# A change to a kernel

A Trainium2 kernel in Tile for eight cores. Each change is traced through the code before it is run; then its result is given, and at the end why.

## The inputs

From the reference program:

~~~python
kernel_name = 'mk_seq_postln_d1_jaxref_r8_38d937'
~~~

The reference program's inputs, by name, type and shape, before any split over the cores:

~~~text
L0_attn_u: bfloat16 [4, 1024, 128]
L0_attn_W_in: bfloat16 [256, 128]
L0_attn_log_lambda: bfloat16 [256]
L0_attn_W_out: bfloat16 [128, 256]
L0_attn_D: bfloat16 [128]
L0_ffn_ln1_w: bfloat16 [128]
L0_ffn_ln2_w: bfloat16 [128]
L0_ffn_Wq: bfloat16 [128, 128]
L0_ffn_bq: bfloat16 [128]
L0_ffn_Wk: bfloat16 [128, 32]
L0_ffn_bk: bfloat16 [32]
L0_ffn_Wv: bfloat16 [128, 32]
L0_ffn_bv: bfloat16 [32]
L0_ffn_qn_w: bfloat16 [8]
L0_ffn_kn_w: bfloat16 [8]
L0_ffn_Wg: bfloat16 [8, 8]
L0_ffn_bg: bfloat16 [8]
L0_ffn_Wo: bfloat16 [128, 128]
L0_ffn_bo: bfloat16 [128]
L0_ffn_Wr: bfloat16 [128, 8]
L0_ffn_br: bfloat16 [8]
L0_ffn_W1: bfloat16 [8, 128, 512]
L0_ffn_b1: bfloat16 [8, 512]
L0_ffn_W2: bfloat16 [8, 256, 128]
L0_ffn_b2: bfloat16 [8, 128]
~~~

## The kernel

This version passes the check below.

~~~python
import numpy as np
import ml_dtypes
import concourse.bass as bass
from concourse import mybir
BF = mybir.dt.bfloat16
F32 = mybir.dt.float32
I32 = mybir.dt.int32
ACTF = mybir.ActivationFunctionType
ALU = mybir.AluOpType
P = 128
NEG = -1.0e30
LIM = 60.0
LIM_BITS = int(np.float32((LIM / 8.0 ** 0.5) ** 0.5).view(np.int32))
def input_shard_spec():
    return {"L0_attn_u": (("core_a", "core_b"), None, None)}
def _tables():
    inv_freq = 1.0 / 10000.0 ** (np.arange(0, 8, 2, dtype=np.float64) / 8.0)
    rope = np.zeros((2, P, 4, 2, 3, 8), np.float32)
    p = np.arange(P)
    for par in range(2):
        for c in range(4):
            toks = [128 * (2 * c + p // 64) + 64 * par + p % 64]
            for b in range(2):
                half = np.where(p < 64, par, 1 - par)
                toks.append(128 * (2 * c + b) + 64 * half + p % 64)
            for h in range(3):
                f = toks[h][:, None] * inv_freq[None, :]
                rope[par, :, c, 0, h, :] = np.concatenate([np.cos(f), np.cos(f)], 1)
                rope[par, :, c, 1, h, :] = np.concatenate([-np.sin(f), np.sin(f)], 1)
    kmask = np.zeros((2, P, 1), np.float32)
    kmask[0, 64:] = 1.0
    bdmask = (p[:, None] // 8 == p[None, :] // 8).astype(np.float32)
    rep = (np.arange(8)[:, None] == p[None, :] % 8).astype(np.float32)
    return rope, kmask, bdmask, rep
def kernel(tc, ins, outs):
    nc = tc.nc
    bf = ml_dtypes.bfloat16
    rope_np, kmask_np, bd_np, rep_np = _tables()
    rk_np = np.concatenate([rope_np.reshape(2, P, 192), kmask_np], 2)
    rope_d = nc.inline_tensor(rk_np.astype(bf), "rope_c")
    bd_d = nc.inline_tensor(bd_np.astype(bf), "bd_c")
    rep_d = nc.inline_tensor(rep_np.astype(bf), "rep_c")
    u, W_in, ll, W_out, D = (ins["L0_attn_" + n] for n in ("u", "W_in", "log_lambda", "W_out", "D"))
    (ln1_w, ln2_w, Wq, bq, Wk, bk, Wv, bv, qn_w, kn_w, Wg, bg, Wo, bo, Wr, br, W1, b1, W2, b2) = (
        ins["L0_ffn_" + n]
        for n in "ln1_w ln2_w Wq bq Wk bk Wv bv qn_w kn_w Wg bg Wo bo Wr br W1 b1 W2 b2".split()
    )
    out = outs[0]
    E_ = mybir.EngineType
    V, S, G, T = nc.vector, nc.scalar, nc.gpsimd, nc.tensor
    def col(ap):
        return ap[:].unsqueeze(1)
    def row(ap, n=P):
        return ap[:].partition_broadcast(n)
    with (
        tc.sbuf_pool(name="const", bufs=1) as cp,
        tc.sbuf_pool(name="work", bufs=2) as wp,
        tc.sbuf_pool(name="pt", bufs=4) as pp,
        tc.psum_pool(name="ps_s", bufs=2) as ps_s,
        tc.psum_pool(name="ps_a", bufs=1) as ps_a,
        tc.psum_pool(name="ps_m", bufs=3) as ps_m,
    ):
        def mm(o, l, r, start=True, stop=True, **k):
            return T.matmul(o, l, r, start=start, stop=stop, skip_group_check=True, **k)
        def psm(shape, dt=F32):
            return ps_m.tile(shape, dt, name="psm", tag="psm")
        def ct(shape, dt, name):
            return cp.tile(shape, dt, name=name)
        u_nat = ct([P, 8, P], BF, "u_nat")
        uv = u[0].rearrange("(b p) d -> p b d", p=P)
        win_nat = ct([P, 2, P], BF, "win_nat")
        wout_nat = ct([P, P, 2], BF, "wout_nat")
        llt = ct([P, 2], BF, "llt")
        Dt = ct([P, 1], BF, "Dt")
        l1 = ct([P, 2], BF, "l1")
        wqkv_n = ct([P, 192], BF, "wqkv_n")
        bqkv = ct([P, 192], BF, "bqkv")
        wqk = ct([P, 2, 8], BF, "wqk")
        rk = ct([P, 193], BF, "rk")
        sm8 = ct([8, 12], BF, "sm8")
        eyeb = ct([P, P], BF, "eyeb")
        eye = ct([P, P], F32, "eye")
        onec = ct([P, 1], BF, "onec")
        epsc = ct([P, 3], F32, "epsc")
        qpd = ct([P, 4, 4, 128], BF, "qpd")
        kpd = ct([P, 8, 128], BF, "kpd")
        vaug = ct([P, 8, 4, 9], BF, "vaug")
        lam = ct([P, 2], F32, "lam")
        oml = ct([P, 2], F32, "oml")
        el = ct([P, 2], F32, "el")
        winT = ct([P, 256], BF, "winT")
        uT = ct([P, 4, 2, 2, 64], BF, "uT")
        xs = [ct([P, 4, 2, 2, 64], BF, f"xs{h}") for h in range(2)]
        KT = ct([P, 8, 4, P], BF, "KT")
        Q4 = ct([P, 4, 4, P], BF, "Q4")
        x1b = ct([P, 4, P], F32, "x1b")
        x1s = ct([P, 4, P], F32, "x1s")
        rope = ct([P, 4, 2, 24, 8], BF, "rope")
        w8 = ct([P, 8], F32, "w8")
        woc = ct([P, 2, P], BF, "woc")
        wot = ct([P, 2, P], F32, "wot")
        wom = ct([P, 2], F32, "wom")
        Df = ct([P, 2], F32, "Df")
        dc = ct([P, P], BF, "dc")
        l1f = ct([P, 2], F32, "l1f")
        wqkv = ct([P, 192], BF, "wqkv")
        rep = ct([8, P], BF, "rep")
        bdm = ct([P, P], BF, "bdm")
        bo_b = ct([P, P], BF, "bo_b")
        wo_n = ct([P, P], BF, "wo_n")
        wr_n = ct([P, 8], BF, "wr_n")
        br_b = ct([P, 8], BF, "br_b")
        w1 = ct([P, 8, 512], BF, "w1")
        w2 = ct([P, 8, 2, P], BF, "w2")
        b1p = ct([16, 512], BF, "b1p")
        b2p = ct([16, P], BF, "b2p")
        one1 = ct([P, 1], F32, "one1")
        wmax = ct([1, 1], F32, "wmax")
        tri = ct([P, 2, P], F32, "tri")
        smax = ct([P, 4, 16], F32, "smax")
        wz = ct([P, 512], BF, "wz")
        wgr = ct([8, 16, 8], BF, "wgr")
        wgbd = ct([P, P], BF, "wgbd")
        bgn = ct([P, 1], F32, "bgn")
        wrf = ct([P, 8], F32, "wrf")
        gather = [ct([P, 8, P], BF, f"gather{c}") for c in range(4)]
        mine = [ct([P, P], BF, f"mine{c}") for c in range(4)]
        rkv = rk[:, 0:192].rearrange("p (c t h d) -> p c t h d", c=4, t=2, h=3)
        kpv = kpd[:].rearrange("p b (g r) -> p b g r", g=4)
        qpv = qpd[:].rearrange("p c j (g r) -> p c (j g) r", g=4)
        spar = nc.gpsimd.partition_id() % 2
        tpar = nc.tensor.partition_id() % 2
        tpar = nc.tensor.snap(tpar)
        toth = nc.tensor.snap(1 - tpar)
        def half(t, c, sel):
            return t[:, c, :, bass.ds(sel, 1), :]
        def loads():
            D_ = nc.sync.dma_start
            D_(out=u_nat[:, 0:2, :], in_=uv[:, 0:2, :])
            nc.scalar.dma_start(out=wqk[:, 1, :], in_=row(kn_w))
            D_(out=wqk[:, 0, :], in_=row(qn_w))
            nc.scalar.dma_start(out=llt[:], in_=ll[:].rearrange("(p h) -> p h", h=2))
            D_(out=win_nat[:], in_=W_in[:, :].rearrange("(p h) d -> p h d", h=2))
            S.preload_act_table_set("natural_log_exp_and_others")
            D_(out=wout_nat[:], in_=W_out[:, :].rearrange("d (p h) -> d p h", h=2))
            nc.gpsimd.dma_start(
                out=rk[:], in_=rope_d[bass.ds(spar, 1), :, :].rearrange("o p a -> (o p) a"),
            )
            G.memset(qpd[:, 2:4], 0.0)
            D_(out=Dt[:], in_=col(D))
            D_(out=u_nat[:, 2:4, :], in_=uv[:, 2:4, :])
            D_(out=wqkv_n[:, 0:128], in_=Wq[:, :])
            D_(out=wqkv_n[:, 128:160], in_=Wk[:, :])
            D_(out=wqkv_n[:, 160:192], in_=Wv[:, :])
            D_(out=l1[:, 0:1], in_=col(ln1_w))
            D_(out=u_nat[:, 4:6, :], in_=uv[:, 4:6, :])
            D_(out=bqkv[:, 0:128], in_=row(bq))
            D_(out=bqkv[:, 128:160], in_=row(bk))
            D_(out=bqkv[:, 160:192], in_=row(bv))
            D_(out=u_nat[:, 6:8, :], in_=uv[:, 6:8, :])
            D_(out=sm8[:, 2:3], in_=col(bg))
            D_(out=sm8[:, 3:11], in_=Wg[:, :])
            D_(out=rep[:], in_=rep_d[:, :])
            D_(out=bdm[:], in_=bd_d[:, :])
            D_(out=l1[:, 1:2], in_=col(ln2_w))
            D_(out=bo_b[:], in_=row(bo))
            D_(out=wo_n[:], in_=Wo[:, :])
            D_(out=wr_n[:], in_=Wr[:, :])
            D_(out=br_b[:], in_=row(br))
            D_(out=w1[:], in_=W1[:, :, :].rearrange("e d f -> d e f"))
            D_(out=w2[:], in_=W2[:, :, :].rearrange("e (h f) d -> f e h d", h=2))
            D_(out=b1p[0:8, :], in_=b1[:, :])
            D_(out=b2p[8:16, :], in_=b2[:, :])
        def expand_rope(c):
            for t in range(2):
                wr_ = wp.tile([P, 1, 8], F32, name="wr_")
                G.tensor_tensor(wr_[:, 0, :], rkv[:, c, t, 0, :], w8[:], ALU.mult)
                G.tensor_copy(rope[:, c, t, 0:16, :], wr_[:].to_broadcast([P, 16, 8]))
            for t in range(2):
                G.tensor_copy(
                    rope[:, c, t, 16:24, :].rearrange("p (b g) d -> p b g d", b=2),
                    rkv[:, c, t, 1:3, :].unsqueeze(2).to_broadcast([P, 2, 4, 8]),
                )
        heads = {}
        def head_in(c):
            pt = psm([P, 1024], BF)
            for b in range(2):
                T.transpose(pt[:, 128 * b : 128 * b + 128], u_nat[:, 2 * c + b, :], eyeb[:])
            S.activation(uT[:, c].rearrange("p a b c -> p (a b c)"), pt[:, 0:256], ACTF.Copy)
        def head_proj(c):
            heads[c] = psm([P, 2, 256]) if c > 1 else ps_s.tile([P, 2, 256], F32, name="hd", tag="sps")
            up = heads[c]
            for h in range(2):
                mm(up[:, h, :], winT[:, 128 * h : 128 * h + 128], uT[:, c].rearrange("p a b c -> p (a b c)"))
        def scan(c, h):
            up = heads[c]
            init = 0.0 if c == 0 else xs[h][:, c - 1, 1, 1, 63:64]
            V.tensor_tensor_scan(
                xs[h][:, c].rearrange("p a b c -> p (a b c)"),
                lam[:, h : h + 1].to_broadcast([P, 256]),
                up[:, h, :], init, ALU.mult, ALU.add,
            )
        def prep(c, lite=False):
            yield 1
            zc = psm([P, 512])
            zcv = zc[:, 0:256].rearrange("p (b s i) -> p b s i", b=2, s=2)
            sels = ((0, tpar), (1, toth))
            for s_, sel in sels:
                mm(zcv[:, :, s_, :], dc[:], half(uT, c, sel), start=(s_ == 0), stop=False)
                mm(zcv[:, :, s_, :], eyeb[:], half(uT, c, sel), start=False, stop=False)
            for h in range(2):
                for s_, sel in sels:
                    mm(zcv[:, :, s_, :], woc[:, h, :], half(xs[h], c, sel), start=False, stop=(h == 1))
            yield 1
            z32 = wp.tile([P, 2, 2, 64], F32, name="z32")
            zv = z32[:].rearrange("p a b c -> p (a b c)")
            if c < 2:
                S.activation(zv, zc[:, 0:256], ACTF.Copy)
            else:
                V.tensor_copy(zv, zc[:, 0:256])
            yield 0
            zof = wp.tile([P, 2, 64], F32, name="zof")
            zcb = wp.tile([P, 3, 2, 64], BF, name="zcb")
            zcv2 = zcb[:].rearrange("p k b i -> p k (b i)")
            zsq = wp.tile([P, 3, 2, 64], BF, name="zsq")
            zsv = zsq[:].rearrange("p k b i -> p k (b i)")
            V.tensor_copy(zcb[:, 0:2].rearrange("p k b i -> p (k b i)"), zv)
            if c < 2:
                S.activation(zsq[:, 0:2].rearrange("p k b i -> p (k b i)"), zv, ACTF.Square)
            else:
                V.tensor_tensor(zsq[:, 0:2].rearrange("p k b i -> p (k b i)"), zv, zv, ALU.mult)
            V.tensor_copy(zcb[:, 2], zcb[:, 0:2, 0, :])
            G.tensor_copy(zof[:], z32[:, :, 0, :])
            yield 1
            G.tensor_copy(zsq[:, 2], zsq[:, 0:2, 0, :])
            qk = zc
            st = zc[:, 256:259]
            zo = zc[:, 260:388]
            for b in range(2):
                mm(st[:, b : b + 1], zsv[:, b], onec[:])
            for b in range(2):
                o = qk[:, 128:256].rearrange("p (t b n) -> p b t n", t=2, b=2)[:, b]
                mm(o, zcv2[:, b], wqkv[:, 128:192].rearrange("p (t n) -> p t n", t=2))
            mm(qk[:, 0:128], zcv2[:, 2], wqkv[:, 0:128])
            mm(st[:, 2:3], zsv[:, 2], onec[:])
            yield 1
            vv = wp.tile([P, 4], F32, name="vv")
            S.activation(vv[:, 0:3], st, ACTF.Ln, scale=1.0 + 1e-6, bias=epsc[:, 0:1])
            av = wp.tile([P, 4], F32, name="av")
            S.activation(av[:, 0:3], vv[:, 0:3], ACTF.Exp, scale=-0.5)
            S.activation(vv[:, 3:4], st[:, 2:3], ACTF.Ln, bias=epsc[:, 1:2])
            S.activation(av[:, 3:4], vv[:, 3:4], ACTF.Exp, scale=-0.5)
            yield 0
            X = wp.tile([P, 192], BF, name="X")
            V.scalar_tensor_tensor(X[:, 0:128], qk[:, 0:128], av[:, 2:3], bqkv[:, 0:128], ALU.mult, ALU.add)
            for b in range(2):
                V.scalar_tensor_tensor(
                    X[:, 128 + 32 * b : 160 + 32 * b], qk[:, 128 + 32 * b : 160 + 32 * b], av[:, b : b + 1],
                    bqkv[:, 128:160], ALU.mult, ALU.add,
                )
            sq = wp.tile([P, 192], BF, name="sq")
            V.tensor_tensor(sq[:], X[:], X[:], ALU.mult)
            t1 = wp.tile([P, 192], BF, name="t1")
            V.tensor_tensor(t1[:], X[:], rope[:, c, 0].rearrange("p h d -> p (h d)"), ALU.mult)
            ss = wp.tile([P, 24], F32, name="ss")
            V.tensor_reduce(ss[:], sq[:].rearrange("p (h d) -> p h d", d=8), mybir.AxisListType.X, ALU.add)
            for b in range(2):
                V.scalar_tensor_tensor(
                    vaug[:, 2 * c + b, :, 0:8],
                    qk[:, 192 + 32 * b : 224 + 32 * b].rearrange("p (g d) -> p g d", d=8), av[:, b : b + 1],
                    bqkv[:, 160:192].rearrange("p (g d) -> p g d", d=8), ALU.mult, ALU.add,
                )
            yield 1
            if not lite:
                T.transpose(zo, zof[:].rearrange("p b i -> p (b i)"), eye[:])
            yield 1
            S.activation(ss[:], ss[:], ACTF.Ln, scale=1.0 / 8, bias=epsc[:, 2:3])
            rr = wp.tile([P, 24], F32, name="rr")
            S.activation(rr[:], ss[:], ACTF.Exp, scale=-0.5)
            t2 = wp.tile([P, 192], BF, name="t2")
            t2v = t2[:].rearrange("p (h a d) -> p h a d", a=2, d=4)
            Xv = X[:].rearrange("p (h a d) -> p h a d", a=2, d=4)
            rv = rope[:, c, 1].rearrange("p h (a d) -> p h a d", a=2)
            for a in range(2):
                V.tensor_tensor(t2v[:, :, a, :], Xv[:, :, 1 - a, :], rv[:, :, a, :], ALU.mult)
            V.tensor_tensor(t1[:], t1[:], t2[:], ALU.add)
            yield 0
            V.tensor_tensor(
                kpv[:, 2 * c : 2 * c + 2, :, 0:8],
                t1[:, 128:192].rearrange("p (b g d) -> p b g d", b=2, d=8),
                rr[:, 16:24].rearrange("p (b g) -> p b g", b=2).unsqueeze(3).to_broadcast([P, 2, 4, 8]),
                ALU.mult,
            )
            V.tensor_tensor(
                qpd[:, c].rearrange("p j (g r) -> p j g r", g=4)[:, :, :, 0:8],
                t1[:, 0:128].rearrange("p (g j d) -> p j g d", j=4, d=8),
                rr[:, 0:16].rearrange("p (g j) -> p j g", j=4).unsqueeze(3).to_broadcast([P, 4, 4, 8]),
                ALU.mult,
            )
            yield 1
            tk = psm([P, 1024], BF)
            tq = ps_s.tile([P, 2, 512], F32, name="tq", tag="sps")[:, 0, :].bitcast(BF) if c == 0 else tk[:, 256:768]
            for b in range(2):
                T.transpose(tk[:, 128 * b : 128 * b + 128], kpd[:, 2 * c + b, :], eyeb[:])
            for j in range(4):
                T.transpose(tq[:, 128 * j : 128 * j + 128], qpd[:, c, j, :], eyeb[:])
            yield 1
            for g in range(4):
                r = slice(32 * g, 32 * g + 32)
                V.tensor_copy(KT[r, 2 * c : 2 * c + 2, g, :], tk[r, 0:256].rearrange("p (b k) -> p b k", b=2))
            if c == 0:
                S.activation(Q4[:, c].rearrange("p j q -> p (j q)"), tq[:, 0:512], ACTF.Copy)
            else:
                V.tensor_copy(Q4[:, c].rearrange("p j q -> p (j q)"), tq[:, 0:512])
            if not lite:
                V.tensor_scalar(x1s[:, c, :], zo, av[:, 3:4], None, ALU.mult)
            yield 1
        units = [(c, kb, gp) for c in range(4) for kb in range(2 * c + 2) for gp in range(2)]
        accs, prs, Os, spss = {}, {}, {}, {}
        def score(i):
            c, kb, gp = units[i]
            q0 = 64 if kb == 2 * c + 1 else 0
            sps = spss[i] = ps_s.tile([P, 2, 4, P], F32, name="sps", tag="sps")
            for gi in range(2):
                mm(sps[:, gi, :, q0:128], KT[:, kb, 2 * gp + gi, :], Q4[:, c, :, q0:128])
        def score_bound():
            V.tensor_reduce(wmax[:], wqk[0:1].rearrange("p a b -> p (a b)"), mybir.AxisListType.X, ALU.max,
                            apply_absolute_value=True)
        def big_scores():
            v = nc.values_load(wmax[:].bitcast(I32), engines=[E_.PE, E_.Activation, E_.DVE, E_.Pool])
            return v > LIM_BITS
        def row_max(c):
            for j in range(4):
                for b in range(c + 1):
                    t = ps_s.tile([P, 2, 4, P], F32, name="smx", tag="sps")
                    for k in range(2):
                        mm(t[:, k], Q4[:, c, j, :], KT[:, 2 * b + k, :, :])
                    if b == c:
                        V.tensor_tensor(t[:], t[:], tri[:].unsqueeze(2).to_broadcast([P, 2, 4, P]), ALU.add)
                    V.tensor_reduce(
                        smax[:, b, 4 * j : 4 * j + 4], t[:].rearrange("p b g k -> p g b k"), mybir.AxisListType.XY, ALU.max,
                    )
            V.tensor_reduce(
                qpv[:, c, :, 8], smax[:, 0 : c + 1, :].rearrange("p b h -> p h b"), mybir.AxisListType.X, ALU.max, negate=True,
            )
        def expo(i):
            c, kb, gp = units[i]
            q0 = 64 if kb == 2 * c + 1 else 0
            sps = spss.pop(i)
            pr = prs[i] = pp.tile([P, 2, 4, P], BF, name="pr")
            S.activation(
                pr[:].rearrange("p a j q -> p (a j) q")[:, :, q0:128],
                sps[:].rearrange("p a j q -> p (a j) q")[:, :, q0:128],
                ACTF.Exp,
            )
            if kb >= 2 * c:
                dq = pr[0:64].rearrange("p a j q -> p (a j) q")[:, :, q0 : q0 + 64]
                G.affine_select(
                    dq, dq, pattern=[[0, 8], [1, 64]], compare_op=ALU.is_ge, fill=0.0, base=0,
                    channel_multiplier=-1,
                )
        def weigh(i):
            c, kb, gp = units[i]
            q0 = 64 if kb == 2 * c + 1 else 0
            pr = prs.pop(i)
            if c not in accs:
                accs[c] = ps_a.tile([P, 16, 9], F32, name="acc", tag="acc")
            acc = accs[c]
            last = kb == 2 * c + 1
            for gi in range(2):
                g = 2 * gp + gi
                for j in range(4):
                    mm(
                        acc[q0:128, 4 * g + j, :], pr[:, gi, j, q0:128], vaug[:, kb, g, :],
                        start=(kb == 0 and g == 0 and j == 0), stop=last,
                    )
            if last and gp == 1:
                rden = wp.tile([P, 16], F32, name="rden")
                V.reciprocal(rden[:], acc[:, :, 8])
                O = Os[c] = wp.tile([P, 16, 8], BF, name="O")
                V.tensor_tensor(O[:], acc[:, :, 0:8], rden[:].unsqueeze(2).to_broadcast([P, 16, 8]), ALU.mult)
        def post(c):
            O = Os.pop(c)
            tail = c == 3
            yield 1
            pa = psm([P, 512])
            oT_ = pa[:, 0:64].bitcast(BF)
            T.transpose(oT_, O[:].rearrange("p h d -> p (h d)"), eyeb[:])
            G.tensor_tensor(x1b[:, c, :], x1s[:, c, :], bo_b[:], ALU.add)
            yield 1
            OT = wp.tile([P, P], BF, name="OT")
            V.tensor_copy(OT[:], oT_)
            yield 1
            gp_ = pa[:, 128:256]
            mm(gp_, wgbd[:], OT[:])
            xT = psm([P, 512])[:, 0:128] if tail else pa[:, 0:128]
            if tail:
                mm(xT, x1b[:, c, :], eye[:], start=True, stop=False)
            yield 1
            tg = wp.tile([P, P], F32, name="tg")
            S.activation(tg[:], gp_, ACTF.Exp, bias=bgn[:], scale=-1.0)
            S.activation(tg[:], tg[:], ACTF.Ln, bias=1.0)
            S.activation(tg[:], tg[:], ACTF.Exp, scale=-1.0)
            og = wp.tile([P, P], BF, name="og")
            V.tensor_tensor(og[:], tg[:], OT[:], ALU.mult)
            yield 1
            if not tail:
                mm(xT, x1b[:, c, :], eye[:], start=True, stop=False)
            mm(xT, wo_n[:], og[:], start=False, stop=True)
            ao = pa[:, 256:384]
            mm(ao, og[:], wo_n[:])
            yield 1
            xTf = wp.tile([P, P], F32, name="xTf")
            S.activation(xTf[:], xT, ACTF.Copy)
            x2 = wp.tile([P, P], F32, name="x2")
            V.tensor_tensor(x2[:], ao, x1b[:, c, :], ALU.add)
            junk = wp.tile([P, P], F32, name="junk")
            ms = wp.tile([P, 1], F32, name="ms")
            V.tensor_tensor_reduce(
                out=junk[:], in0=x2[:], in1=x2[:], op0=ALU.mult, op1=ALU.add, scale=1.0 / P, scalar=1e-6,
                accum_out=ms[:],
            )
            xTb = wp.tile([P, P], BF, name="xTb")
            V.tensor_scalar(xTb[:], xTf[:], l1f[:, 1:2], None, ALU.mult)
            yield 1
            lg = pa[:, 384:392]
            mm(lg, xTf[:], wrf[:])
            r2 = wp.tile([P, 1], F32, name="r2")
            lm = wp.tile([P, 1], F32, name="lm")
            s2 = wp.tile([P, 1], F32, name="s2")
            S.activation(lm[:], ms[:], ACTF.Ln)
            S.activation(r2[:], lm[:], ACTF.Exp, scale=-0.5)
            S.activation(s2[:], lm[:], ACTF.Exp, scale=0.5)
            x12 = wp.tile([P, P], F32, name="x12")
            G.tensor_tensor(x12[:], x1s[:, c, :], x2[:], ALU.add)
            yield 1
            lgs = wp.tile([P, 8], F32, name="lgs")
            V.scalar_tensor_tensor(lgs[:], lg, r2[:], br_b[:], ALU.mult, ALU.add)
            mx = wp.tile([P, 1], F32, name="mx")
            V.tensor_reduce(mx[:], lgs[:], mybir.AxisListType.X, ALU.max)
            eq = wp.tile([P, 8], F32, name="eq")
            V.tensor_scalar(eq[:], lgs[:], mx[:], None, ALU.is_ge)
            cnt = wp.tile([P, 8], F32, name="cnt")
            V.tensor_tensor_scan(cnt[:], one1[:].to_broadcast([P, 8]), eq[:], 0.0, ALU.mult, ALU.add)
            oh = wp.tile([P, 16], BF, name="oh")
            V.scalar_tensor_tensor(oh[:, 0:8], cnt[:], 1.0, eq[:], ALU.is_equal, ALU.mult)
            V.tensor_scalar(oh[:, 8:16], oh[:, 0:8], r2[:], None, ALU.mult)
            yield 1
            mk = wp.tile([P, 8, P], BF, name="mk")
            hm = wp.tile([P, 8, P], BF, name="hm")
            if tail:
                mbs = ps_s.tile([P, 2, 4, P], F32, name="mbs", tag="sps")
                mb = [mbs[:, 0], mbs[:, 1]]
            else:
                mb = [None, None]
            def mask(i):
                if not tail:
                    t = psm([P, 4, P])
                    mb[i] = t[:]
                for e in range(4):
                    k = 8 + 4 * i + e
                    mm(mb[i][:, e, :], oh[:, k : k + 1].to_broadcast([P, P]), eyeb[:])
            def mask_out(i):
                if i == 0:
                    S.activation(mk[:, 4 * i : 4 * i + 4, :], mb[i], ACTF.Copy)
                else:
                    V.tensor_copy(mk[:, 4 * i : 4 * i + 4, :], mb[i])
            def mask_in(i):
                V.tensor_tensor(
                    hm[:, 4 * i : 4 * i + 4, :], mk[:, 4 * i : 4 * i + 4, :],
                    xTb[:].unsqueeze(1).to_broadcast([P, 4, P]), ALU.mult,
                )
            if not tail:
                yield 1
                yield 1
            oT = pa[:, 400:464].bitcast(BF)
            T.transpose(oT[0:16, :], oh[:], eyeb[:])
            mask(0)
            yield 1
            mask_out(0)
            ohT = wp.tile([16, P], BF, name="ohT")
            V.tensor_copy(ohT[:], oT[0:16, :])
            mask_in(0)
            yield 1
            mask(1)
            yield 1
            mask_out(1)
            mask_in(1)
            yield 1
            uu = psm([P, 4, P])
            def up_(e):
                for f in range(4):
                    mm(uu[:, f, :], w1[:, e, 128 * f : 128 * f + 128], hm[:, e, :],
                       start=(e == 0 and f == 0), stop=False)
            for e in range(3):
                up_(e)
            yield 1
            yield 1
            for e in range(3, 6):
                up_(e)
            yield 1
            yield 1
            for e in range(6, 8):
                up_(e)
            for f in (2, 3, 0, 1):
                mm(uu[:, f, :], b1p[:, 128 * f : 128 * f + 128], ohT[:], start=False, stop=True)
            yy = pa[:, 0:128]
            mm(yy, ohT[:], b2p[:], start=True, stop=False)
            yield 1
            tt = wp.tile([P, 2, P], F32, name="tt")
            S.activation(tt[:], uu[:, 2:4, :], ACTF.Exp, scale=-1.0)
            S.activation(tt[:], tt[:], ACTF.Ln, bias=1.0)
            S.activation(tt[:], tt[:], ACTF.Exp, scale=-1.0)
            act = wp.tile([P, 2, P], BF, name="act")
            V.tensor_tensor(act[:], tt[:], uu[:, 0:2, :], ALU.mult)
            yield 1
            am = wp.tile([P, 2, 8, P], BF, name="am")
            for h in range(2):
                yield 1
                V.tensor_tensor(
                    am[:, h], mk[:], act[:, h, :].unsqueeze(1).to_broadcast([P, 8, P]), ALU.mult
                )
                yield 1
                for e in range(8):
                    mm(yy, am[:, h, e, :], w2[:, e, h, :], start=False, stop=(h == 1 and e == 7))
            yield 1
            z2 = wp.tile([P, P], F32, name="z2")
            V.scalar_tensor_tensor(z2[:], yy, s2[:], x12[:], ALU.mult, ALU.add)
            bs = wp.tile([P, 6], F32, name="bs")
            V.bn_stats(bs[:], z2[:])
            mv = wp.tile([P, 2], F32, name="mv")
            V.bn_aggr(mv[:], bs[:])
            yield 1
            rf = wp.tile([P, 1], F32, name="rf")
            S.activation(rf[:], mv[:, 1:2], ACTF.Ln, bias=epsc[:, 1:2])
            S.activation(rf[:], rf[:], ACTF.Exp, scale=-0.5)
            yield 1
            V.tensor_scalar(mine[c][:], z2[:], mv[:, 0:1], rf[:], ALU.subtract, ALU.mult)
            send(c)
        ov = out[:, :, :].rearrange("b (c h s i) d -> c h i b s d", c=4, h=2, s=2)
        def send(c):
            with tc.collective(replica_groups=[list(range(8))], shared_outs=[gather[c][:]], sems=1) as cc:
                (recv,) = cc.sems
                inc = cc.remote_dma_broadcast_einops(gather[c][:], mine[c][:], remote_sem=recv, repeat="R p f -> S p R f")
                cc.wait_inc(recv, inc, acquire=[gather[c][:]])
            for h in range(2):
                for s_ in range(2):
                    (nc.sync, nc.scalar if c == 3 else nc.sync)[s_].dma_start(
                        out=ov[c, h, :, :, s_, :],
                        in_=gather[c][64 * h : 64 * h + 64].rearrange("p (b s) d -> p b s d", s=2)[:, :, s_, :],
                    )
        def late_weights():
            pt = psm([P, 512])
            V.tensor_copy(wgr[:], sm8[:, 3:11].unsqueeze(1).to_broadcast([8, 16, 8]))
            mm(pt[:, 0:128], rep[:], wgr[:].rearrange("p a b -> p (a b)"))
            mm(pt[:, 128:129], rep[:], sm8[:, 2:3])
            V.tensor_tensor(wgbd[:], pt[:, 0:128], bdm[:], ALU.mult)
            V.tensor_scalar(bgn[:], pt[:, 128:129], -1.0, None, ALU.mult)
            V.tensor_copy(l1f[:, 1:2], l1[:, 1:2])
            V.tensor_scalar(wrf[:], wr_n[:], l1f[:, 1:2], None, ALU.mult)
        def warm(k):
            t = psm([P, 512])
            for _ in range(k):
                mm(t[:], eyeb[:], wz[:])
        def step(g, n=1):
            for _ in range(n):
                next(g, None)
        def advance(g):
            while next(g, 1) == 0:
                pass
        def first():
            pt = psm([P, 1024], BF)
            for h in range(2):
                T.transpose(pt[:, 128 * h : 128 * h + 128], win_nat[:, h, :], eyeb[:])
            V.tensor_copy(winT[:], pt[:, 0:256])
            S.activation(el[:], llt[:], ACTF.Exp, scale=-1.0)
            S.activation(
                KT[:, 0:4].rearrange("p b g k -> p b (g k)"), wz[:].unsqueeze(1).to_broadcast([P, 4, 512]), ACTF.Copy,
            )
            V.tensor_scalar_add(el[:], el[:], 1.0)
            V.reciprocal(lam[:], el[:])
            V.tensor_scalar(oml[:], lam[:], -1.0, 1.0, ALU.mult, ALU.add)
            head_proj(0)
            pt = psm([P, 1024], BF)
            for h in range(2):
                T.transpose(pt[:, 128 * h : 128 * h + 128], wout_nat[:, :, h], eyeb[:])
            for h in range(2):
                S.activation(wot[:, h, :], pt[:, 128 * h : 128 * h + 128], ACTF.Copy, scale=oml[:, h : h + 1],
                             accum_out=wom[:, h : h + 1])
            scan(0, 0)
            V.tensor_copy(Df[:, 0:1], Dt[:])
            V.tensor_scalar(Df[:, 1:2], Dt[:], 1.0 / P, 1.0 / P, ALU.mult, ALU.add)
            V.tensor_scalar(dc[:], eye[:], Df[:, 0:1], Df[:, 1:2], ALU.mult, ALU.subtract)
            scan(0, 1)
            V.tensor_scalar(wom[:], wom[:], 1.0 / P, None, ALU.mult)
            for h in range(2):
                V.tensor_scalar(woc[:, h, :], wot[:, h, :], wom[:, h : h + 1], None, ALU.subtract)
        def masks():
            for c in range(4):
                for h in range(2):
                    G.memset(qpv[64 * h : 64 * h + 64, c, :, 9 + 2 * c + h], NEG)
            G.memset(kpv[:, :, :, 8], 1.0)
            for b in range(8):
                G.tensor_copy(kpv[:, b, :, 9 + b], rk[:, 192:193].to_broadcast([P, 4]))
            G.memset(vaug[:, :, :, 8], 1.0)
        def w8_():
            G.tensor_tensor(w8[:], wqk[:, 0, :], wqk[:, 1, :], ALU.mult)
            G.tensor_scalar(w8[:], w8[:], 8.0 ** -0.5, None, ALU.mult)
        def wqkv_():
            V.tensor_copy(l1f[:, 0:1], l1[:, 0:1])
            V.tensor_scalar(wqkv[:], wqkv_n[:], l1f[:, 0:1], None, ALU.mult)
        def take_max():
            first()
            masks()
            w8_()
            wqkv_()
            G.memset(KT[:, 4:8], 0.0)
            G.memset(tri[:], 0.0)
            G.affine_select(tri[:, 0, 0:64], tri[:, 0, 0:64], pattern=[[-1, 64]], compare_op=ALU.is_ge, fill=NEG,
                            base=0, channel_multiplier=1)
            G.affine_select(tri[:, 1, 0:64], tri[:, 1, 0:64], pattern=[[-1, 64]], compare_op=ALU.is_ge, fill=NEG,
                            base=-64, channel_multiplier=1)
            G.memset(tri[0:64, 1, 64:128], NEG)
            for c in range(4):
                if c:
                    head_in(c)
                    head_proj(c)
                    for h in range(2):
                        scan(c, h)
                expand_rope(c)
                for _ in prep(c, lite=True):
                    pass
                row_max(c)
        with tc.manual_schedule(engines={E_.PE, E_.Activation, E_.DVE, E_.Pool}):
            W = (2, 1, 2, 2, 2)
            V.memset(eyeb[:], 0.0)
            G.affine_select(eyeb[:], eyeb[:], pattern=[[-1, P]], compare_op=ALU.not_equal, fill=1.0, base=0,
                            channel_multiplier=1)
            V.memset(onec[:], 1.0 / P)
            for k, e in enumerate((1e-11, 1e-5, 1e-6)):
                V.memset(epsc[:, k : k + 1], e)
            V.memset(one1[:], 1.0)
            V.memset(wz[:], 0.0)
            V.memset(b1p[:], 0.0)
            V.memset(b2p[:], 0.0)
            loads()
            V.tensor_copy(eye[:], eyeb[:])
            V.memset(kpd[:], 0.0)
            V.memset(qpd[:, 0:2], 0.0)
            score_bound()
            head_in(0)
            big = big_scores()
            with tc.If(big):
                take_max()
            first()
            head_in(1)
            warm(2)
            head_proj(1)
            masks()
            w8_()
            expand_rope(0)
            pr_ = [prep(c) for c in range(4)]
            p0, p1 = pr_[0], pr_[1]
            step(p0, 2)
            wqkv_()
            scan(1, 0)
            step(p0, 2)
            expand_rope(1)
            step(p0)
            step(p0)
            scan(1, 1)
            step(p0)
            step(p1, 3)
            step(p0, 2)
            step(p1)
            step(p0)
            step(p1)
            step(p0)
            step(p1)
            step(p0)
            G.memset(KT[:, 4:8], 0.0)
            expand_rope(2)
            expand_rope(3)
            n = len(units)
            gens = [(0, p1), (3, pr_[2]), (11, pr_[3])]
            starts = {0: 0, 1: 0, 2: 0}
            score(0)
            for i in range(n):
                c = units[i][0]
                if i in (1, 5):
                    head_in(2 + i // 5)
                    head_proj(2 + i // 5)
                if i == 4:
                    late_weights()
                live = [g for t, g in gens if i >= t]
                for g in live:
                    advance(g)
                expo(i)
                if i + 1 < n:
                    if units[i + 1][0] != c:
                        step(pr_[c + 1], 20)
                    score(i + 1)
                if i >= 2:
                    weigh(i - 2)
                    k = units[i - 2][0]
                    if k != units[i - 1][0]:
                        gens.append((i + (3, 2, 1, 1)[k], post(k)))
                if i in (1, 2, 5, 6):
                    scan(2 + i // 5, (i + i // 5 - 1) % 2)
                for g in live:
                    advance(g)
            weigh(n - 2)
            weigh(n - 1)
            for t, g in gens:
                step(g, 60)
            step(post(3), 60)
~~~

## The check

Each version is built for the chip and then run in the instruction-level simulator with its race detector on. The run must end, and the outputs must be finite and agree with the reference within bounds. A version can fail by a data race, a semaphore race, a deadlock, NaN or inf, wrong values, a read of memory that it has not written, or a refusal by the build. The simulator fills memory that was never written with NaN and refuses most reads of bytes that still belong to an earlier tile. Tile gives a tile its slot at its first write; tiles of one tag take their slots in the order in which the code first writes them, while other ready work may be reordered; a deadlock over slots is found when the kernel is built.

## Change 1, to the kernel above

~~~diff
--- before.py
+++ after.py
@@ -188,10 +188,13 @@
                 T.transpose(pt[:, 128 * b : 128 * b + 128], u_nat[:, 2 * c + b, :], eyeb[:])
             S.activation(uT[:, c].rearrange("p a b c -> p (a b c)"), pt[:, 0:256], ACTF.Copy)
         def head_proj(c):
-            heads[c] = psm([P, 2, 256]) if c > 1 else ps_s.tile([P, 2, 256], F32, name="hd", tag="sps")
-            up = heads[c]
+            heads[c] = up = ps_s.tile([P, 2, 256], F32, name="hd", tag="sps")
             for h in range(2):
                 mm(up[:, h, :], winT[:, 128 * h : 128 * h + 128], uT[:, c].rearrange("p a b c -> p (a b c)"))
+        def head_out(c):
+            up = cp.tile([P, 2, 256], F32, name=f"up{c}")
+            S.activation(up[:], heads[c][:], ACTF.Copy)
+            heads[c] = up
         def scan(c, h):
             up = heads[c]
             init = 0.0 if c == 0 else xs[h][:, c - 1, 1, 1, 63:64]
@@ -297,6 +300,8 @@
                 rr[:, 0:16].rearrange("p (g j) -> p j g", j=4).unsqueeze(3).to_broadcast([P, 4, 4, 8]),
                 ALU.mult,
             )
+            if c and not lite:
+                V.tensor_scalar(x1s[:, c, :], zo, av[:, 3:4], None, ALU.mult)
             yield 1
             tk = psm([P, 1024], BF)
             tq = ps_s.tile([P, 2, 512], F32, name="tq", tag="sps")[:, 0, :].bitcast(BF) if c == 0 else tk[:, 256:768]
@@ -312,7 +317,7 @@
                 S.activation(Q4[:, c].rearrange("p j q -> p (j q)"), tq[:, 0:512], ACTF.Copy)
             else:
                 V.tensor_copy(Q4[:, c].rearrange("p j q -> p (j q)"), tq[:, 0:512])
-            if not lite:
+            if c == 0 and not lite:
                 V.tensor_scalar(x1s[:, c, :], zo, av[:, 3:4], None, ALU.mult)
             yield 1
         units = [(c, kb, gp) for c in range(4) for kb in range(2 * c + 2) for gp in range(2)]
@@ -661,35 +666,38 @@
             expand_rope(0)
             pr_ = [prep(c) for c in range(4)]
             p0, p1 = pr_[0], pr_[1]
+            head_in(2)
             step(p0, 2)
             wqkv_()
             scan(1, 0)
             step(p0, 2)
+            head_proj(2)
             expand_rope(1)
             step(p0)
+            head_out(2)
             step(p0)
             scan(1, 1)
+            head_in(3)
             step(p0)
             step(p1, 3)
+            head_proj(3)
             step(p0, 2)
             step(p1)
             step(p0)
             step(p1)
             step(p0)
             step(p1)
+            head_out(3)
             step(p0)
             G.memset(KT[:, 4:8], 0.0)
             expand_rope(2)
             expand_rope(3)
             n = len(units)
-            gens = [(0, p1), (3, pr_[2]), (11, pr_[3])]
+            gens = [(0, p1), (2, pr_[2]), (11, pr_[3])]
             starts = {0: 0, 1: 0, 2: 0}
             score(0)
             for i in range(n):
                 c = units[i][0]
-                if i in (1, 5):
-                    head_in(2 + i // 5)
-                    head_proj(2 + i // 5)
                 if i == 4:
                     late_weights()
                 live = [g for t, g in gens if i >= t]
@@ -704,9 +712,9 @@
                     weigh(i - 2)
                     k = units[i - 2][0]
                     if k != units[i - 1][0]:
-                        gens.append((i + (3, 2, 1, 1)[k], post(k)))
-                if i in (1, 2, 5, 6):
-                    scan(2 + i // 5, (i + i // 5 - 1) % 2)
+                        gens.append((i + (1, 2, 1, 1)[k], post(k)))
+                if i in (0, 1, 4, 5):
+                    scan(2 + i // 4, i % 2)
                 for g in live:
                     advance(g)
             weigh(n - 2)
~~~

### Trace

1. Hunks in order.
 - `head_proj`: every chunk now takes a `ps_s` tile, tag "sps" (2 slots, 4 KiB or 2 banks each). Chunks 2 and 3 previously took `psm`.
 - `head_out(c)`: new. It makes a const tile `up{c}` of [P,2,256] F32, written by ScalarE from `heads[c]`, and rebinds the dict entry.
 - `prep`: the `x1s` write moves before the tk transposes for c of 1 to 3, and stays at the end for c = 0.
 - Prologue: `head_in`, `head_proj` and `head_out` for 2 and 3 are spread between the steps of p0 and p1.
 - Loop: the `head_in`/`head_proj` calls go, pr_[2] starts at i = 2, post(0) starts one trip after its append, and scans run at i = 0, 1, 4, 5.

2. Yields of `prep`, numbered: Y1 start, Y2 zc matmuls, Y3 z32 (0), Y4 zcb/zsq, Y5 qk/st matmuls, Y6 av (0), Y7 X/vaug, Y8 zo transpose, Y9 rr/t2 (0), Y10 kpd/qpd, Y11 tk/tq, Y12 copies out. The prologue then reads: p0 Y1-2, scan(1,0), p0 Y3-4, head_proj(2), p0 Y5, head_out(2), p0 Y6, scan(1,1), head_in(3), p0 Y7, p1 Y1-3, head_proj(3), p0 Y8-9, p1 Y4, p0 Y10, p1 Y5, p0 Y11, p1 Y6, head_out(3), p0 Y12.

3. Can the two sps slots deadlock in the prologue? First writes run hd0, hd1, hd2, hd3, tq, sps0, sps1.
 - hd2 needs hd0 free; its last readers are `scan(0, 0)` and `scan(0, 1)` inside `first()`, already issued.
 - hd3 needs hd1 or hd2 free; scan(1,1) is issued before head_proj(3), and on DVE nothing ahead of it waits for a later PE instruction.
 - tq at p0 Y11 needs hd2 free, which head_out(2) gives.
 - sps0 and sps1 need hd3 and tq free: head_out(3), and the Q4 activation at Y12. Both precede `score(0)` and `score(1)`.
 Every third tile waits only on instructions issued earlier on in-order engines, so no cycle forms here.

4. Does head_out see complete data? hd2's matmuls read `winT` (from `first()`) and uT[:,2], which ScalarE writes in head_in(2) before the p0 steps. head_out(2) sits on ScalarE between zsq of p0 and its Ln, and PE issued hd2 before p0's Y5 matmuls. PSUM in and SBUF out is legal for ScalarE. The [P,2,256] F32 tile is 2 KiB, one bank. Both `start=True` matmuls of the bank use disjoint columns and nothing accumulates, and the PSUM page of the Trainium skill says `first_mm` clears bits, not data.

5. Who reads `up{c}`? `scan(2 + i // 4, i % 2)`: i = 0 gives (2,0), i = 1 (2,1), i = 4 (3,0), i = 5 (3,1). All four pairs occur once. The initial value for chunk 2 is xs[h][:,1], from scan(1,h) in the prologue; for chunk 3 it is xs[h][:,2]. The scan now has two SBUF streams, `lam` and `up`, both starting at partition 0, so the quadrant hang on the VectorE page cannot apply. Data is still fp32.

6. Is the `take_max` branch broken by the rebinding? There head_proj(c) is followed by scan directly from PSUM and head_out is not called; the main path rebinds heads[0] to heads[3] afterwards. Its sps order is hd, tq (c = 0 only), then the smx tiles, each read by DVE or ScalarE before the slot is needed. The `x1s` lines are guarded by `not lite`. Closed.

7. psm (3 slots) in the prologue: head_in(0), the win and wout transposes, head_in(1), warm, head_in(2), zc0, head_in(3), zc1, tk0. zc0 lives until p0 Y12. At zc1 the live set is zc0 and zc1, since head_in(3)'s copy to uT is already on ScalarE. At tk0 the set is zc0, zc1, tk0: three, which fits.

8. First loop trips. i = 0: p1 Y7, then scan(2,0), then Y8. i = 1: Y9-Y10, which include `x1s[:, 1]` reading zo written at Y8; scan(2,1); Y11 takes tk1, live zc0 gone, so it fits. i = 2: p1 Y12, pr_[2] Y1, then Y2 reads xs[h][:,2]. Is that xs ready? scan(2,1) ran at i = 1, so yes; starting at 2 is legal.

9. Middle trips. i = 3: pr_[2] Y4, Y5. i = 4: late_weights takes a psm beside zc2; Y7, Y8. i = 5: Y10, weigh(3) finishes chunk 0 and appends post(0) at 6, scan(3,1), Y11. i = 6: Y12 frees tk2, then post(0) passes its first yield and takes pa0. x1s[:,0] comes from p0 Y12; wgbd, bgn, l1f and wrf from i = 4. All precede their reads.

10. Does the earlier post(0) overfill psm? Post advances two yields per trip: mask(0) at i = 11, mask(1) at i = 12, uu at i = 13. pr_[3] starts at i = 11: zc3 at 11, Y8 at 13, Y10 then Y11 at 14. At 11 the set is pa0, zc3, mb0; at 12, mb0 is read out before mb1; at 13, mb1 is read out and uu comes: pa0, zc3, uu, full. At i = 14 Y11 asks for tk3 while uu lives until post's tt/act at i = 16. A fourth tile would deadlock unless zc3 is free.

11. Is zc3 free at that point? Its readers are z32 (Y3), st (Y6), qk (Y7) and zo. zo's only read is `V.tensor_scalar(x1s[:, c, :], zo, ...)`, now under `if c and not lite` at Y10, before `tk = psm(...)`. The Y12 copy is under `c == 0`, and tq for c = 3 lies in tk. So zc3 is released by DVE before PE needs its slot. The moved line closes this.

12. Later trips. i = 15: Y12 frees tk3, then post(1) takes pa1 beside pa0 and uu0. i = 16 frees uu0. pa0's last read, z2, falls at i = 19; post(1)'s mask(0) is at i = 20. send(0) comes at i = 20, on its own gather tile and semaphore. post(1) starts at 15 and post(2) at 26 as before; never more than two posts overlap in the work pool. Last trips through i = 39 and post(3) are unchanged, and scores alternate the two sps slots with expo(i) freeing each.

13. Space: `up2` and `up3` add 4 KiB per partition. The const tiles come to roughly 70 KiB, work about 40 KiB and pt 8 KiB, far below the roughly 208 KiB usable on the SBUF page. PSUM stays at 4 + 1 + 3 banks.

14. Weighing: no step left an unordered access, an unwritten read or a slot cycle. The riskiest new access is tk3 at i = 14 with pa0 and uu live; the `if c and not lite` write of x1s at Y10 closes it. The forecast is a pass.

Verdict before the run: it passes the check (chance of passing: 90 in 100).

### Result

The version passed the check.

## Why change 1 passed

A near version deadlocked:

~~~text
concourse.bass_interp.DeadlockException: Deadlock detected!
Tile psm_1446 (needed by I-1447, InstMatmult from kernel.py::307) is waiting for a slot of tag 'psm' (without tag= or offset=, a tile's tag is its name) of pool 'ps_m' (bufs=3); all of that tag's slots are held by psm_1204, psm_1319, psm_1410.
If the tiles on a line above must be live at the same time, raise bufs= for their tag or give some of them another tag.
Core 0, ins I-1448, InstMatmult from kernel.py::307 deadlocked waiting for instruction I-1447, InstMatmult from kernel.py::307 to start in instruction I-1448
[cut]
~~~

From that version to this one:

~~~diff
--- before.py
+++ after.py
@@ -301,4 +301,6 @@
                 ALU.mult,
             )
+            if c and not lite:
+                V.tensor_scalar(x1s[:, c, :], zo, av[:, 3:4], None, ALU.mult)
             yield 1
             tk = psm([P, 1024], BF)
@@ -316,5 +318,5 @@
             else:
                 V.tensor_copy(Q4[:, c].rearrange("p j q -> p (j q)"), tq[:, 0:512])
-            if not lite:
+            if c == 0 and not lite:
                 V.tensor_scalar(x1s[:, c, :], zo, av[:, 3:4], None, ALU.mult)
             yield 1
~~~

The riskiest point is trip i = 14, where PE first writes `tk` of `prep(3)` from the three "psm" slots. Because `(1, 2, 1, 1)[k]` starts `post(0)` at i = 6, its `pa` and `uu` are live by i = 13. `uu` is read out only at i = 16, and `pa` at i = 19. The third slot is `zc` of `prep(3)`, so `tk` fits only if `zc` has already been released.

The line that keeps this right is the early `V.tensor_scalar(x1s[:, c, :], zo, av[:, 3:4], None, ALU.mult)` under `if c and not lite`, the last read of `zc`, issued before `tk = psm([P, 1024], BF)`.

The near version read `zo` only after the `KT` and `Q4` copies out of `tk`. Its message says `psm_1446`, needed by I-1447, finds all slots held by `psm_1204`, `psm_1319` and `psm_1410`; these are likely `pa`, `zc` and `uu`, names the message does not give. `zc` then waits for `tk`, and the matmuls that lead to releasing `uu` and `pa` queue behind `tk` on PE.

The slot rule comes from the message. In the original kernel `(3, 2, 1, 1)[k]` put `uu` at i = 15, after this write.

The trace in hindsight. Steps 10 and 11 decided it: the count of `pa`, `zc` and `uu` at i = 13, then the moved `x1s` line. The recount agrees: `post(0)` reaches `uu` at its sixteenth yield, i = 13; `prep(3)` reaches `tk` at its eleventh yield, i = 14. The near version's message confirms the full set of three slots, and its differing lines confirm the remedy. The pass also settles the slot orders of steps 3, 7 and 12 in the builder and simulator; a run on a chip is not run.

To carry over. When a change starts one generator earlier, recount the live tiles of each shared PSUM tag at every first write, and check that the last read of a tile whose slot that write needs is not queued behind readers of the new tile and does not wait for work queued behind the write.
